# A change to a kernel

A Trainium2 kernel in raw Bass. Each change is traced through the code before it is run; then its result is given, and at the end why.

## The inputs

The reference program's inputs, by name, type and shape:

~~~text
L0_attn_a_x: float32 [16, 256, 128]
L0_attn_a_Wq: float32 [128, 128]
L0_attn_a_bq: float32 [128]
L0_attn_a_Wk: float32 [128, 128]
L0_attn_a_bk: float32 [128]
L0_attn_a_Wv: float32 [128, 128]
L0_attn_a_bv: float32 [128]
L0_attn_a_Wo: float32 [128, 128]
L0_attn_a_bo: float32 [128]
L0_attn_a_rw: float32 [16, 8, 64]
L0_attn_b_Wq: float32 [128, 128]
L0_attn_b_bq: float32 [128]
L0_attn_b_Wk: float32 [128, 128]
L0_attn_b_bk: float32 [128]
L0_attn_b_Wv: float32 [128, 128]
L0_attn_b_bv: float32 [128]
L0_attn_b_Wo: float32 [128, 128]
L0_attn_b_bo: float32 [128]
L0_ffn_wqkv: float32 [2, 128, 1536]
L0_ffn_q_scale: float32 [2, 64]
L0_ffn_k_scale: float32 [2, 64]
L0_ffn_wo: float32 [2, 512, 128]
L0_ffn_ln_g: float32 [2, 128]
L0_ffn_ln_b: float32 [2, 128]
L0_ffn_w1: float32 [2, 128, 682]
L0_ffn_b1: float32 [2, 682]
L0_ffn_w2: float32 [2, 341, 128]
L0_ffn_b2: float32 [2, 128]
~~~

## The kernel

This version passes the check below. Parts that the changes do not touch are left out, as marked.

~~~python
from contextlib import ExitStack, contextmanager
import numpy as np
import concourse.bass as bass
from concourse import mybir
F32 = mybir.dt.float32
F32R = mybir.dt.float32r
BF16 = mybir.dt.bfloat16
ACT = mybir.ActivationFunctionType
ALU = mybir.AluOpType
AX = mybir.AxisListType
P = 128
SEQS, SEQ, DIM = 16, 256, 128
TOK = SEQS * SEQ
PAIR = 2 * SEQ
PAIRS = TOK // PAIR
DEPTH = 2
HEADS, DH, WINDOW = 8, 64, 64
INNER = HEADS * DH
CHUNKS = INNER // P
HID = int(DIM * 4 * 2 / 3)
# ... lines 21 to 26 left out
def rotary_tables():
    half = np.arange(0, DH, 2, dtype=np.float64)
# ... lines 29 to 56 left out
def load_block(nc, K):
    with nc.Block() as block:
        @block.sync
        def _(sp):
            sp.dma_start(K.ident[:], K.d["c_ident"]).then_inc(K.s.const_in, 16)
            sp.dma_start(K.tok[:], K.d["L0_attn_a_x"].rearrange("b (u p) c -> p (b u) c", p=P)).then_inc(K.s.x_in, 16)
            sp.dma_start(K.rot[:], K.d["c_rot"]).then_inc(K.s.const_in, 16)
            sp.dma_start(K.rsum[:, 0, 0, 0:2 * P], K.d["c_mask"]).then_inc(K.s.const_in, 16)
            sp.dma_start(K.mean_w[:], K.d["c_mean"]).then_inc(K.s.const_in, 16)
            sp.dma_start(K.cent_w[:], K.d["c_cent"]).then_inc(K.s.const_in, 16)
            sp.wait_ge(K.s.const_in, 16 * 5)
        @block.gpsimd
        def _(pool):
            for semaphore in K.s.primed:
                pool.sem_inc(semaphore, 1)
            pool.memset(K.eps[:], EPS_LN)
            pool.memset(K.ssb[:], SS_BIAS)
            pool.memset(K.rsb[:], float(20.0 * np.log(2.0)))
        @block.tensor
        def _(pe):
            pe.wait_ge(K.s.const_in, 16 * 5)
            pe.wait_ge(K.s.x_in, 16)
            for j in range(PAIRS):
                if j >= 2:
                    pe.wait_ge(K.s.xt_out, j - 1)
                for q in range(4):
                    mm = pe.transpose(K.proj[j % 2][:, q * P:(q + 1) * P], K.tok[:, 4 * j + q, :], K.ident[:])
                mm.then_inc(K.s.xt_done, 1)
        @block.vector
        def _(dve):
            dve.wait_ge(K.s.const_in, 16 * 5)
            dve.tensor_copy(K.mask[:], K.rsum[:, 0, 0, 0:2 * P])
            dve.tensor_copy(K.identb[:], K.ident[:])
            for j in range(PAIRS):
                dve.wait_ge(K.s.xt_done, j + 1)
                dve.tensor_copy(K.X[:, j * PAIR:(j + 1) * PAIR], K.proj[j % 2][:]).then_inc(K.s.xt_out, 1)
def store_block(nc, K):
    with nc.Block() as block:
        @block.vector
        def _(dve):
            for j in range(PAIRS):
                sl = slice(j * PAIR, (j + 1) * PAIR)
                dve.tensor_tensor(K.X[:, sl], K.X[:, sl], K.Y[:, sl], ALU.add).then_inc(K.s.fin_sum, 1)
            for j in range(PAIRS):
                dve.wait_ge(K.s.fin_t, j + 1)
                dve.tensor_copy(K.tok[:, 4 * j:4 * j + 4, :], K.proj[j % 2][:].rearrange("p (q c) -> p q c", c=P)).then_inc(K.s.fin_out, 1)
        @block.tensor
        def _(pe):
            for j in range(PAIRS):
                pe.wait_ge(K.s.fin_sum, j + 1)
                if j >= 2:
                    pe.wait_ge(K.s.fin_out, j - 1)
                for q in range(4):
                    t0 = j * PAIR + q * P
                    mm = pe.transpose(K.proj[j % 2][:, q * P:(q + 1) * P], K.X[:, t0:t0 + P], K.ident[:])
                mm.then_inc(K.s.fin_t, 1)
        @block.sync
        def _(sp):
            out = K.out.rearrange("b (u p) c -> p (b u) c", p=P)
            for j in range(PAIRS):
                sp.wait_ge(K.s.fin_out, j + 1)
                sp.dma_start(out[:, 4 * j:4 * j + 4, :], K.tok[:, 4 * j:4 * j + 4, :]).then_inc(K.s.stored, 16)
            sp.wait_ge(K.s.stored, 16 * PAIRS)
def norm_block(nc, K, n, add_y=False, shift=False, affine=False, split=False):
    S = K.s
# ... lines 122 to 126 left out
            def _(pool):
                pool.memset(K.lns[:], 0.0)
    with nc.Block() as block:
# ... lines 130 to 151 left out
        def _(pe):
            with pe.Fori(0, HALF_RUN) as i:
                g = n * HALF_RUN + i
                for b in range(2):
                    pe.wait_ge(S.ln_src, 2 * g + b + 1)
                    pe.wait_ge(S.ln_cent, 1 + 2 * g + b)
                    pe.matmul(K.proj[b][:], K.mean_w[:], K.lns[:, b], start=True, stop=True).then_inc(S.ln_mean, 1)
                for b in range(2):
                    pe.wait_ge(S.ln_sq, 2 * g + b + 1)
                    pe.matmul(K.sc[b][:], K.mean_w[:], K.lnq[:, b], start=True, stop=True).then_inc(S.ln_var, 1)
# ... lines 162 to 175 left out
        def _(dve):
            with dve.Fori(0, HALF_RUN) as i:
# ... lines 178 to 185 left out
                for b in range(2):
                    t0 = (i * 2 + b) * PAIR
                    sl = bass.ds(t0, PAIR)
# ... lines 189 to 194 left out
                for b in range(2):
                    if split:
                        t0 = (i * 2 + b) * PAIR
                        sl = bass.ds(t0, PAIR)
# ... lines 199 to 207 left out
    S = K.s
# ... lines 209 to 251 left out
def attention_block(nc, K, n):
    S = K.s
    pt = K.pt
# ... lines 255 to 258 left out
    slot = lambda t: 3 * (t // 2) + 2 * (t % 2)
    with nc.Block() as block:
# ... lines 261 to 283 left out
        def _(pe):
# ... lines 285 to 303 left out
            def scores(i):
# ... lines 305 to 314 left out
                for s in range(2):
                    for w in (1, 0, 3, 2):
                        first = s * SEQ + max(0, w - 1) * WINDOW
                        keys = slice(first, s * SEQ + (w + 1) * WINDOW)
                        rows = slice(s * SEQ + w * WINDOW, s * SEQ + (w + 1) * WINDOW)
                        at = s * SEQ + w // 2 * P
                        for e in range(2):
                            r = slice(e * DH, (e + 1) * DH)
                            mm = pe.matmul(K.sc[e][w % 2 * 64:w % 2 * 64 + 64, at:at + keys.stop - keys.start],
# ... lines 324 to 326 left out
            def turn_probabilities(i):
                for e in range(2):
                    pe.wait_ge(S.f_pn, 2 * TILES * n + 2 * i + e + 1)
                    pe.wait_ge((S.f_tq, S.f_tk)[e], TILES * n + min(i + LEAD, TILES))
                    for k in range(4):
                        mm = pe.transpose(pt[e][:, tokens(k)], K.prob[:, i % 2, e, k], K.ident[:])
                    mm.then_inc(S.f_pt, 1)
            def attend(i):
# ... lines 335 to 343 left out
                for s in range(2):
                    for k, (q0, q1) in enumerate(((0, P), (P, P + 64), (P + 64, SEQ))):
                        for e in range(2):
# ... lines 347 to 349 left out
                            mm = pe.matmul(K.ob[e * DH:(e + 1) * DH, s * SEQ + q0:s * SEQ + q1],
                                           K.v[:, b, 3 * s + k, hc], K.ptb[:, r, e, blk, q], start=True, stop=True)
                mm.then_inc(S.f_pv, 1)
            def turn_tile(i, j, w):
# ... lines 354 to 358 left out
                for c in range(CHUNKS):
                    mm = pe.transpose(pt[w][:, tokens(c)], K.sm[:, j % 2, w, tokens(c)], K.ident[:])
                mm.then_inc((S.f_ttq, S.f_ttk)[w], 1)
            def project(i):
                p, c = divmod(i, 4)
                pe.wait_ge(S.f_ot, TILES * n + i + 1)
                if c == 0 and p >= 1:
                    pe.wait_ge(S.f_y, PAIRS * n + p)
                pe.matmul(K.ss[:], K.wo[:, c], K.ot[:, c], start=(c == 0), stop=(c == CHUNKS - 1)).then_inc(S.f_wo, 1)
# ... lines 368 to 385 left out
        def _(dve):
# ... lines 387 to 408 left out
            def maxima(i):
                for e in range(2):
                    dve.wait_ge(S.f_sc, 2 * TILES * n + 2 * i + e + 1)
                    dve.tensor_reduce(K.nmax[:, e], blocks(K.sc[e][:]), AX.X, ALU.max, negate=True).then_inc(S.f_mx, 1)
# ... lines 413 to 417 left out
            def inverses(i):
                dve.wait_ge(S.f_ex, 2 * TILES * n + 2 * i + 2)
                dve.reciprocal(K.rden[:, i % 2], K.den[:, i % 2]).then_inc(S.f_rd, 1)
# ... lines 421 to 426 left out
            def residual(p):
                sl = slice(p * PAIR, (p + 1) * PAIR)
                dve.wait_ge(S.f_wo, TILES * n + 4 * (p + 1))
                dve.tensor_tensor(K.Y[:, sl], K.ss[:], K.Y[:, sl], ALU.add).then_inc(S.f_y, 1)
# ... lines 431 to 457 left out
        def _(act):
# ... lines 459 to 465 left out
            def exponentials(i):
                r = i % 2
                for e in range(2):
# ... lines 469 to 471 left out
                    for k in range(4):
                        ins = act.activation(K.prob[:, r, e, k], K.sc[e][:, tokens(k)], ACT.Exp,
                                             bias=K.nmax[:, e, k:k + 1], accum_out=K.den[:, r, e, k:k + 1])
# ... lines 475 to 480 left out
            def keep_output(i):
# ... lines 482 to 484 left out
                act.copy(K.ot[:, i % 4], K.ob[:]).then_inc(S.f_ot, 1)
            def keep_values(m):
# ... lines 487 to 490 left out
                act.copy(K.v[:, q % 2, slot(t)], K.ob[:]).then_inc(S.f_ve, 1)
            def inverse_norms(j):
                act.wait_ge(S.f_cl, TILES * n + j + 1)
                act.activation(K.lss[:], K.ssc[:], ACT.Ln, scale=SS_SCALE, bias=K.ssb[:]).then_inc(S.f_ln, 1)
# ... lines 495 to 497 left out
                act.activation(K.rnt[:, j % 2], K.lss[:], ACT.Exp, scale=-0.5, bias=K.rsb[:]).then_inc(S.f_rn, 1)
            def keep_queries(j):
# ... lines 500 to 503 left out
                act.copy(K.qT[:, q % 2, :, tokens(t)], blocks(pt[0][:])).then_inc(S.f_tq, 1)
# ... lines 505 to 521 left out
        def _(pool):
            def normalise(i):
                r = i % 2
                for e in range(2):
                    pool.wait_ge(S.f_rd, TILES * n + i + 1)
                    pool.tensor_tensor(K.prob[:, r, e], K.prob[:, r, e], K.rden[:, r, e].unsqueeze(2).broadcast_to([P, 4, P]),
                                       ALU.mult).then_inc(S.f_pn, 1)
            def sums(j):
                r = j % 2
                for w in range(2):
# ... lines 532 to 534 left out
                    pool.tensor_tensor(K.sm[:, r, w], K.m1[:, r, w], K.m2[:, r, w], ALU.add).then_inc(S.f_sum, 1)
            def scale(j):
                r = j % 2
                for w in (1, 0):
                    pool.wait_ge(S.f_sum, 2 * TILES * n + 2 * j + w + 1)
                    pool.wait_ge(S.f_rn, TILES * n + j + 1)
                    pool.tensor_tensor(heads(K.sm[:, r, w]), heads(K.sm[:, r, w]),
                                       K.rnt[:, r, w * HEADS:(w + 1) * HEADS].unsqueeze(2).broadcast_to([P, HEADS, DH]),
                                       ALU.mult).then_inc(S.f_scl, 1)
            def low_parts(q):
                pool.wait_ge(S.f_hi, PAIRS * n + q + 1)
                pool.tensor_tensor(K.hlo[:, q % 2], K.hs[:, q % 2], K.hhi[:, q % 2].bitcast(F32), ALU.subtract).then_inc(S.f_lo, 1)
# ... lines 547 to 557 left out
def mlp_block(nc, K, n):
    S = K.s
# ... lines 560 to 564 left out
    with nc.Block() as block:
        @block.sync
        def _(sp):
            for k, (p0, p1) in enumerate(SHIFTS):
                c0, c1 = p0 * PAIR, p1 * PAIR
                sp.dma_start(K.shifted[0:64, c0:c1], K.Y[0:64, c0:c1]).then_inc(S.g_h[k], 16)
                sp.dma_start(K.shifted[64:128, c0:c1].rearrange("p (s t) -> p s t", t=SEQ)[:, :, 1:SEQ],
                             K.Y[64:128, c0:c1].rearrange("p (s t) -> p s t", t=SEQ)[:, :, 0:SEQ - 1]).then_inc(S.g_h[k], 16)
        @block.gpsimd
        def _(pool):
            pool.memset(K.shifted[64:128].rearrange("p (s t) -> p s t", t=SEQ)[:, :, 0:1], 0.0).then_inc(S.g_z, 1)
        @block.tensor
        def _(pe):
# ... lines 578 to 591 left out
            def up(x):
# ... lines 593 to 597 left out
                for side in (1, 0):
                    bank = (K.proj if side else K.sc)[x % 2]
# ... lines 600 to 603 left out
                    lo = side * HID + h0
                    pe.matmul(bank[0:hn, :], K.w1_hi[:, lo:lo + hn], K.hhi[:, b], start=True, stop=False)
                    pe.matmul(bank[0:hn, :], K.w1_hi[:, lo:lo + hn], K.hlo[:, b], start=False, stop=False)
                    pe.matmul(bank[0:hn, :], K.w1_lo[:, lo:lo + hn], K.hhi[:, b], start=False, stop=True).then_inc(S.up, 1)
            def down(x):
# ... lines 609 to 616 left out
                pe.matmul(K.ob[:], K.w2[0:hn, m], K.u[0:hn, x % 2], start=(m == 0), stop=(m == NM - 1)).then_inc(S.dn, 1)
# ... lines 618 to 629 left out
        def _(act):
# ... lines 631 to 636 left out
            def inverse_root(p):
                act.wait_ge(S.g_var, PAIRS * n + p + 1)
                act.activation(K.lnl[:, p % 2], var[p % 2][:], ACT.Ln, bias=K.eps[:]).then_inc(S.g_ln, 1)
# ... lines 640 to 642 left out
                act.activation(K.lnr[:, p % 2], K.lnl[:, p % 2], ACT.Exp, scale=-0.5).then_inc(S.g_rs, 1)
            def gelu(x):
# ... lines 645 to 649 left out
                act.activation(K.gl[0:hn, x % 2], K.proj[x % 2][0:hn, :], ACT.Gelu,
                               bias=K.colb[0:hn, 2 * m + 1:2 * m + 2]).then_inc(S.gl, 1)
# ... lines 652 to 660 left out
        def _(dve):
            def normal(p):
                dve.wait_ge(S.g_rs, PAIRS * n + p + 1)
                dve.scalar_tensor_tensor(K.normed[:, pair(p)], cent[p % 4][:], K.colp[:, 0:1], K.lnr[:, p % 2],
                                         ALU.mult, ALU.mult).then_inc(S.g_t, 1)
            def split(p):
# ... lines 667 to 670 left out
                dve.tensor_scalar(K.hhi[:, b], K.normed[:, pair(p)], K.colp[:, 1:2], None, ALU.add).then_inc(S.g_hi, 1)
                dve.wait_ge(S.g_hi, PAIRS * n + p + 1)
                dve.scalar_tensor_tensor(K.hlo[:, b], K.normed[:, pair(p)], K.colp[:, 1:2], K.hhi[:, b].bitcast(F32),
                                         ALU.add, ALU.subtract).then_inc(S.g_lo, 1)
            def gate(x):
# ... lines 676 to 679 left out
                if x >= 2:
                    dve.wait_ge(S.dn, UPS * n + x - 1)
                dve.scalar_tensor_tensor(K.u[0:hn, x % 2], K.sc[x % 2][0:hn, :], K.colb[0:hn, 2 * m:2 * m + 1],
                                         K.gl[0:hn, x % 2], ALU.add, ALU.mult).then_inc(S.u, 1)
            def residual(p):
                dve.wait_ge(S.dn, UPS * n + NM * (p + 1))
                dve.scalar_tensor_tensor(K.Y[:, pair(p)], K.ob[:], K.colp[:, 2:3], K.Y[:, pair(p)], ALU.add, ALU.add).then_inc(S.ff_y, 1)
# ... lines 687 to 701 left out
def linear_attention_block(nc, K, A):
    S = K.s
    d = K.d
    maps = (K.proj[0], K.proj[1], K.sc[0], K.sc[1])
    proj, kvt, num, den = K.pt[0], K.pt[1], K.ob, K.ss
    with nc.Block() as block:
        @block.gpsimd
        def _(pool):
            pool.memset(A.bd[:], 0.0).then_inc(S.a_zero, 1)
            pool.memset(A.k2[:], 0.0)
            pool.memset(A.v[:], 1.0)
            pool.memset(A.eps[:], A_EPS)
        @block.sync
        def _(sp):
# ... lines 716 to 719 left out
            sp.dma_start(A.bv[:], d["L0_attn_a_bv"].partition_broadcast(P)).then_inc(S.a_in, 16)
# ... lines 721 to 725 left out
        def _(dve):
            dve.wait_ge(S.a_in, 16 * (9 + A_HEADS))
            dve.tensor_copy(A.w_hi[:], A.w[:, 0:3]).then_inc(S.a_whi, 1)
            dve.wait_ge(S.a_whi, 1)
            dve.tensor_tensor(A.w_lo[:], A.w[:, 0:3], A.w_hi[:].bitcast(F32), ALU.subtract)
    with nc.Block() as block:
        @block.tensor
        def _(pe):
# ... lines 734 to 737 left out
            def query_key(g, w):
                sl = slice(g * PAIR, (g + 1) * PAIR)
# ... lines 740 to 743 left out
                split_product(proj[:], (A.w_hi[:, w], A.w_lo[:, w]), (K.HI[:, sl], K.LO[:, sl])).then_inc(S.a_q, 1)
            def values(g):
                pe.wait_ge(S.a_qk, 2 * g + 2)
                for t in range(4):
                    ts = slice(g * PAIR + t * P, g * PAIR + (t + 1) * P)
                    mm = split_product(proj[:, t * P:(t + 1) * P], (K.HI[:, ts], K.LO[:, ts]), (A.w_hi[:, 2], A.w_lo[:, 2]))
                mm.then_inc(S.a_q, 1)
# ... lines 751 to 770 left out
            def key_values(g, s):
# ... lines 772 to 776 left out
                for r in range(2):
                    for u in range(2):
                        for c in range(4):
                            m, t, at = 2 * c + r, 2 * s + u, (2 * s + r) * P
                            mm = pe.matmul(kvt[32 * c:32 * c + 32, at:at + P], A.v[:, b, t, m], A.kp[:, t, m * P:(m + 1) * P],
                                           start=(u == 0), stop=(u == 1))
                mm.then_inc(S.a_kv, 1)
            def turn(g):
                pe.wait_ge(S.a_kve, g + 1)
                for x in range(4):
                    mm = pe.transpose(kvt[:, x * P:(x + 1) * P], A.kvs[:, x * P:(x + 1) * P], K.ident[:])
                mm.then_inc(S.a_t, 1)
            def attend(g, s):
# ... lines 790 to 796 left out
                for kind, bank in enumerate((num, den)):
                    for r in range(2):
                        for c in range(4):
                            mm = pe.matmul(bank[32 * c:32 * c + 32, s * SEQ:(s + 1) * SEQ], A.k2[:, s, r, 2 * c + kind],
                                           A.qp[:, b, 2 * c + r, s * SEQ:(s + 1) * SEQ], start=(r == 0), stop=(r == 1))
                mm.then_inc(S.a_o, 1)
            def project(g):
                pe.wait_ge(S.a_on, g + 1)
                pe.matmul(num[:], A.w[:, 3], A.on[:], start=True, stop=True).then_inc(S.a_w, 1)
# ... lines 806 to 808 left out
            for g in range(PAIRS + 1):
                now, after, before = g < PAIRS, g + 1 < PAIRS, g >= 1
# ... lines 811 to 837 left out
        def _(act):
            act.preload_act_table_set("natural_log_exp_and_others")
            def keep(g, w):
                act.wait_ge(S.a_q, 3 * g + w + 1)
                if g >= 2:
                    act.wait_ge((S.a_fq, S.a_fk)[w], 8 * (g - 1))
                act.activation((A.q, A.k)[w][:, g % 2], proj[:], ACT.Identity, bias=A.b[:, w:w + 1]).then_inc(S.a_qk, 1)
# ... lines 845 to 853 left out
            def inverse(g):
                act.wait_ge(S.a_o, 2 * g + 2)
                act.activation(A.lnd[:], den[:], ACT.Ln, bias=A.eps[:]).then_inc(S.a_ln, 1)
# ... lines 857 to 859 left out
                act.activation(A.rd[:], A.lnd[:], ACT.Exp, scale=-1.0).then_inc(S.a_rd, 1)
            keep(0, 0)
            keep(0, 1)
            for g in range(PAIRS + 1):
                now, after, before = g < PAIRS, g + 1 < PAIRS, g >= 1
# ... lines 865 to 878 left out
        def _(pool):
            for g in range(PAIRS):
                for x in range(4):
                    a, jp = divmod(x, 2)
                    for kk in range(2):
                        j = 2 * jp + kk
                        part = A.kp[:, 2 * a:2 * a + 2, j * 256:(j + 1) * 256]
                        pool.wait_ge(S.a_kr, 8 * g + 2 * x + kk + 1)
                        pool.tensor_tensor(part, part, A.eps[:].unsqueeze(2).broadcast_to([P, 2, 256]), ALU.add).then_inc(S.a_ke, 1)
        @block.vector
        def _(dve):
            def keep_values(g):
# ... lines 891 to 893 left out
                dve.tensor_tensor(A.v[:, g % 2, :, :, 0:16], proj[:].rearrange("p (t m d) -> p t m d", t=4, d=16),
                                  A.bv[:].rearrange("p (m d) -> p m d", d=16).unsqueeze(1).broadcast_to([P, 4, A_M, 16]),
                                  ALU.add).then_inc(S.a_v, 1)
            def positive(g, x):
                a, jp = divmod(x, 2)
                for kk in range(2):
# ... lines 900 to 903 left out
                    dve.tensor_scalar(A.qp[:, g % 2, m], maps[2 + kk][:], 0.0, A_EPS, ALU.max, ALU.add).then_inc(S.a_qe, 1)
# ... lines 905 to 907 left out
            def select(g):
# ... lines 909 to 911 left out
                for r in range(2):
                    ins = dve.tensor_tensor(A.k2[:, :, r, :, 16 * r:16 * r + 16],
                                            kvt[:].rearrange("p (s r c d) -> p s r c d", s=2, r=2, d=16)[:, :, r],
                                            A.hm[:].unsqueeze(1).unsqueeze(1).broadcast_to([P, 2, A_M, 16]), ALU.mult)
                ins.then_inc(S.a_k2, 1)
            def divide(g):
# ... lines 918 to 920 left out
                dve.tensor_tensor(A.on[:], num[:], A.rd[:], ALU.mult).then_inc(S.a_on, 1)
            def residual(g):
                sl = slice(g * PAIR, (g + 1) * PAIR)
                dve.wait_ge(S.a_w, g + 1)
                dve.scalar_tensor_tensor(K.X[:, sl], num[:], A.b[:, 2:3], K.X[:, sl], ALU.add, ALU.add).then_inc(S.a_x, 1)
            keep_values(0)
            for g in range(PAIRS + 1):
                now, after, before = g < PAIRS, g + 1 < PAIRS, g >= 1
                if now:
                    positive(g, 0)
                if before:
                    select(g - 1)
                if g >= 2:
                    residual(g - 2)
# ... lines 935 to 937 left out
                    positive(g, 3)
                if after:
                    keep_values(g + 1)
                if before:
                    divide(g - 1)
                if now:
                    keep_key_values(g)
            residual(PAIRS - 1)
B_HEADS, B_G, B_DH = 16, 16, 8
B_T = SEQ // B_HEADS
B_ROWS = 2
# ... lines 949 to 962 stand in the diff
            pool.memset(B.rd[:], 0.0)
            pool.memset(B.ks[:].bitcast(F32), 0.0)
        @block.sync
# ... lines 966 to 1079 stand in the diff
            def spread(q):
                pe.wait_ge(S.b_z, q + 1)
                for ah in range(2):
# ... lines 1083 to 1134 stand in the diff
                                            src.unsqueeze(3).broadcast_to([P, 4, 4, B_T]),
# ... lines 1136 to 1188 stand in the diff
        self.x_in = new("x_in")
        self.xt_done = new("xt_done")
        self.xt_out = new("xt_out")
        self.fin_sum = new("fin_sum")
        self.fin_t = new("fin_t")
        self.fin_out = new("fin_out")
        self.stored = new("stored")
        self.ln_src = new("ln_src")
        self.ln_mean = new("ln_mean")
        self.ln_cent = new("ln_cent")
        self.ln_sq = new("ln_sq")
        self.ln_var = new("ln_var")
        self.ln_log = new("ln_log")
        self.ln_rstd = new("ln_rstd")
        self.ln_nrm = new("ln_nrm")
# ... lines 1204 to 1206 left out
        self.w_hi = new("w_hi")
# ... lines 1208 to 1253 left out
        self.dn = new("dn")
# ... lines 1255 to 1267 left out
        self.a_kve = new("a_kve")
        self.a_t = new("a_t")
        self.a_k2 = new("a_k2")
        self.a_o = new("a_o")
        self.a_ln = new("a_ln")
        self.a_rd = new("a_rd")
        self.a_on = new("a_on")
        self.a_w = new("a_w")
        self.a_x = new("a_x")
        self.b_in = new("b_in")
        self.b_whi = new("b_whi")
        self.b_full = new("b_full")
# ... lines 1280 to 1286 stand in the diff
        self.b_ex = new("b_ex")
        self.b_rd = new("b_rd")
        self.b_rc = new("b_rc")
        self.b_rs = new("b_rs")
        self.b_kh = new("b_kh")
        self.b_tr = new("b_tr")
        self.b_mx = new("b_mx")
        self.b_r = new("b_r")
        self.b_z = new("b_z")
# ... lines 1296 to 1303 stand in the diff
    with ExitStack() as ctx:
        def sb(name, shape, dt=F32):
            return ctx.enter_context(nc.sbuf_tensor(f"ffn{rep}_" + name, shape, dt))
        K.wqkv_hi = sb("wqkv_hi", [P, 3, INNER], F32R)
        K.wqkv_lo = sb("wqkv_lo", [P, 3, INNER], F32R)
        K.w1_hi = sb("w1_hi", [P, 6 * P], F32R)[:, 0:2 * HID]
        K.w1_lo = sb("w1_lo", [P, 6 * P], F32R)[:, 0:2 * HID]
        K.wo = sb("wo", [P, CHUNKS, P])
        K.w2 = sb("w2", [P, 3, P])
        K.colb = sb("colb", [P, 6])
        K.cols = sb("cols", [P, 4, DH])
        K.tab = sb("tab", [P, 2, 4, DH])
        K.hhi = sb("hhi", [P, 2, PAIR], F32R)
        K.hlo = sb("hlo", [P, 2, PAIR], F32R)
        K.v = sb("v", [P, 2, 6, INNER])
        K.ss16 = sb("ss16", [P, 2 * HEADS])
        K.ssc = sb("ssc", [P, 2 * HEADS])
        K.lss = sb("lss", [P, 2 * HEADS])
        K.rnt = sb("rnt", [P, 2, 2 * HEADS])
        K.nmax = sb("nmax", [P, 2, 4])
        K.den = sb("den", [P, 2, 2, 4])
        K.rden = sb("rden", [P, 2, 2, 4])
        K.prob = sb("prob", [P, 2, 2, 4, P])
        K.ptb = sb("ptb", [P, 2, 2, 4, P])
        K.ot = sb("ot", [P, CHUNKS, PAIR])
        K.m1, K.m2, K.sm = K.pa, K.pb, K.rsum
        K.sq, K.hs = K.rn[:, 0], K.rn[:, 1]
        K.qT = sb("qT", [P, 2, CHUNKS, PAIR])
        K.kT = sb("kT", [P, 2, CHUNKS, PAIR])
        K.normed, K.shifted = (x[:].rearrange("p b c t -> p (b c t)") for x in (K.qT, K.kT))
        K.stage = K.v[:].rearrange("p a b c -> p (a b c)")
        K.stage1 = K.ot[:].rearrange("p a b -> p (a b)")[:, 0:2 * HID]
        with nc.Block() as block:
            @block.gpsimd
            def _(pool):
                pool.memset(K.hs, 0.0)
        with nc.Fori(0, DEPTH) as l:
# ... lines 1341 to 1344 left out
def linear_attention(nc, K):
    with ExitStack() as ctx:
        def sb(name, shape, dt=F32):
            return ctx.enter_context(nc.sbuf_tensor("linear_" + name, shape, dt))
        A = Bag()
# ... lines 1350 to 1352 left out
        A.bv = sb("bv", [P, P])
        A.hm = sb("hm", [P, 16])
        A.bd = sb("bd", [P, 4 * A_F])
        A.w_hi = sb("w_hi", [P, 3, P], F32R)
        A.w_lo = sb("w_lo", [P, 3, P], F32R)
# ... lines 1358 to 1365 left out
        A.rd = sb("rd", [P, PAIR])
        A.on = sb("on", [P, PAIR])
        linear_attention_block(nc, K, A)
def column_attention(nc, K):
    with ExitStack() as ctx:
        def sb(name, shape, dt=F32):
            return ctx.enter_context(nc.sbuf_tensor("column_" + name, shape, dt))
        B = Bag()
        B.w = sb("w", [P, 4, P])
        B.b = sb("b", [P, 4])
        B.bs = sb("bs", [P, 2])
        B.w_hi = sb("w_hi", [P, 3, P], F32R)
        B.w_lo = sb("w_lo", [P, 3, P], F32R)
        B.full = sb("full", [P, 2, PAIR])
        B.hi = sb("hi", [P, 2, PAIR], F32R)
        B.lo = sb("lo", [P, 2, PAIR], F32R)
        B.qs = sb("qs", [P, 2, B_G, B_RUN], F32R)
        B.ks = sb("ks", [P, 2, B_G, B_RUN], F32R)
        B.kh = sb("kh", [P, 2, B_RUN // B_T, SEQ], F32R)
        B.E = sb("E", [P, 8, 2, SEQ])
        B.nm = sb("nm", [P, 8, 2])
        B.dn = sb("dn", [P, 8, 2])
        B.rd = sb("rd", [P, 4, 4, 2, 4])
        B.r = sb("r", [P, SEQ])
# ... lines 1390 to 1397 stand in the diff
    with nc.sbuf_tensor(stage + "_HI", [P, TOK], F32R) as K.HI, nc.sbuf_tensor(stage + "_LO", [P, TOK], F32R) as K.LO:
        yield
def build(nc, d, out):
    with ExitStack() as ctx:
        K = Bag()
        K.d, K.out = d, out
        K.s = Semaphores(lambda name: ctx.enter_context(nc.semaphore(name)))
        def sb(name, shape, dt=F32):
            return ctx.enter_context(nc.sbuf_tensor(name, shape, dt))
        def ps(name):
            return ctx.enter_context(nc.psum_tensor(name, [P, 512], F32))
        K.X = sb("X", [P, TOK])
        K.Y = sb("Y", [P, TOK])
        K.tok = K.Y[:].rearrange("p (j c) -> p j c", c=P)
        K.ident = sb("ident", [P, P])
        K.identb = sb("identb", [P, P], BF16)
        K.rot = sb("rot", [P, 2, 4, DH])
        K.mask = sb("mask", [P, 2 * P], BF16)
        K.mean_w = sb("mean_w", [P, P])
        K.cent_w = sb("cent_w", [P, P])
        K.eps = sb("eps", [P, 1])
        K.ssb = sb("ssb", [P, 1])
        K.rsb = sb("rsb", [P, 1])
        K.colp = sb("colp", [P, 3])
        K.rn = sb("rn", [P, 2, 2, PAIR])
        K.pa = sb("pa", [P, 2, 2, PAIR])
        K.pb = sb("pb", [P, 2, 2, PAIR])
        K.rsum = sb("rsum", [P, 2, 2, PAIR])
        K.lns, K.lnd, K.lnq, K.lnl, K.lnr, K.lnf, K.lng = (
            K.pa[:, 0], K.pa[:, 1], K.pb[:, 0], K.pb[:, 1], K.rsum[:, 0], K.rsum[:, 1], K.rn[:, 0])
        K.gl = K.pa[:, 0]
        K.u = K.pa[:, 1]
        K.proj = [ps("proj0"), ps("proj1")]
        K.sc = [ps("sc0"), ps("sc1")]
        K.pt = [ps("pt0"), ps("pt1")]
        K.ss, K.ob = ps("ss"), ps("ob")
# ... lines 1434 to 1447 left out
OUT_SHAPE = (SEQS, SEQ, DIM)
def kernel(**inputs):
# ... lines 1450 to 1453 left out
    d = {k: nc.dram_tensor(k, a.shape, mybir.dt.from_np(a.dtype), kind="ExternalInput").ap() for k, a in arrays.items()}
    out = nc.dram_tensor("out", OUT_SHAPE, F32, kind="ExternalOutput").ap()
# ... lines 1456 to 1458 left out
~~~

## The check

Each version is built for the chip and then run in the instruction-level simulator with its race detector on. The run must end, and the outputs must be finite and agree with the reference within bounds. A version can fail by a data race, a semaphore race, a deadlock, NaN or inf, wrong values, a read of memory that it has not written, or a refusal by the build. The simulator fills memory that was never written with NaN and refuses most reads of bytes that still belong to an earlier tile.

## Change 1, to the kernel above

~~~diff
--- before.py
+++ after.py
@@ -949,14 +949,16 @@
 B_RUN = SEQ // B_ROWS
 B_STEP = P // B_ROWS
 B_PER = 4 // B_ROWS
-B_ORDER = (0, 2, 1, 3)
-B_LOADS = 16 * 8 * B_ROWS
+B_HALVES = ((0, 2), (1, 3))
+B_WRITES = 16 * 4 * 4
+B_LOADS = 16 * 10
 B_SCALE = float(np.float32(1.0 / np.sqrt(DIM)))
 def column_attention_block(nc, K, B):
     S = K.s
     d = K.d
     score_banks = (K.proj[0], K.proj[1], K.sc[0], K.sc[1])
     row_banks = (K.ss, K.pt[1])
+    written, loaded = (S.b_out0, S.b_out1), (S.b_ld0, S.b_ld1)
     with nc.Block() as block:
         @block.gpsimd
         def _(pool):
@@ -966,114 +968,120 @@
         def _(sp):
             for k, name in enumerate(("Wq", "Wk", "Wv", "Wo")):
                 sp.dma_start(B.w[:, k], d["L0_attn_b_" + name]).then_inc(S.b_in, 16)
-            for k, name in enumerate(("bq", "bk", "bv", "bo")):
-                sp.dma_start(B.b[:, k:k + 1], d["L0_attn_b_" + name].rearrange("(p o) -> p o", o=1)).then_inc(S.b_in, 16)
+            for k, name in enumerate(("bq", "bk")):
+                for x in range(B_DH):
+                    sp.dma_start(B.b[x * B_G:(x + 1) * B_G, k:k + 1],
+                                 d["L0_attn_b_" + name].rearrange("(g x o) -> x g o", x=B_DH, o=1)[x], allow_slow_non_contiguous=True).then_inc(S.b_in, 16)
+            for k, name in enumerate(("bv", "bo")):
+                sp.dma_start(B.b[:, 2 + k:3 + k], d["L0_attn_b_" + name].rearrange("(p o) -> p o", o=1)).then_inc(S.b_in, 16)
             sp.dma_start(B.sel[:], d["c_sel"]).then_inc(S.b_in, 16)
             sp.dma_start(B.dm[:], d["c_dm"]).then_inc(S.b_in, 16)
         @block.vector
         def _(dve):
-            dve.wait_ge(S.b_in, 16 * 10)
-            dve.tensor_copy(B.w_hi[:], B.w[:, 0:3]).then_inc(S.b_whi, 1)
+            dve.wait_ge(S.b_in, 16 * 24)
+            by_x = lambda w: w.rearrange("p j (x g) -> p j x g", g=B_G)
+            by_g = lambda w: w.rearrange("p j (g x) -> p j x g", x=B_DH)
+            dve.tensor_copy(by_x(B.w_hi[:, 0:2]), by_g(B.w[:, 0:2])).then_inc(S.b_whi, 1)
+            dve.tensor_copy(B.w_hi[:, 2], B.w[:, 2]).then_inc(S.b_whi, 1)
             dve.tensor_scalar(B.bs[:], B.b[:, 0:2], B_SCALE, None, ALU.mult)
-            dve.wait_ge(S.b_whi, 1)
-            dve.tensor_tensor(B.w_lo[:], B.w[:, 0:3], B.w_hi[:].bitcast(F32), ALU.subtract)
-    with nc.Block() as block:
-        @block.tensor
-        def _(pe):
-            with pe.Fori(0, PAIRS) as g:
-                sl = bass.ds(g * PAIR, PAIR)
-                for j in range(3):
-                    bank = (K.proj[0], K.proj[1], K.sc[0])[j]
-                    pe.wait_ge(S.b_full, 1 + 3 * g + j)
-                    pe.matmul(bank[:], B.w_hi[:, j], K.HI[:, sl], start=True, stop=False)
-                    pe.matmul(bank[:], B.w_hi[:, j], K.LO[:, sl], start=False, stop=False)
-                    pe.matmul(bank[:], B.w_lo[:, j], K.HI[:, sl], start=False, stop=True).then_inc(S.b_proj, 1)
-        @block.vector
-        def _(dve):
-            with dve.Fori(0, PAIRS) as g:
-                sl = bass.ds(g * PAIR, PAIR)
-                for j in range(2):
-                    dve.wait_ge(S.b_proj, 3 * g + j + 1)
-                    dve.wait_ge(S.b_lo, 1 + 2 * g + j)
-                    dve.tensor_scalar(B.full[:, j], K.proj[j][:], B_SCALE, B.bs[:, j:j + 1], ALU.mult, ALU.add).then_inc(S.b_full, 1)
-                dve.wait_ge(S.b_proj, 3 * g + 3)
-                dve.tensor_scalar(K.Y[:, sl], K.sc[0][:], B.b[:, 2:3], None, ALU.add).then_inc(S.b_full, 1)
-        @block.scalar
-        def _(act):
-            with act.Fori(0, PAIRS) as g:
-                for j in range(2):
-                    act.wait_ge(S.b_full, 1 + 3 * g + j + 1)
-                    act.wait_ge(S.b_out, 1 + 64 * g)
-                    act.copy(B.hi[:, j], B.full[:, j]).then_inc(S.b_hi, 1)
-        @block.gpsimd
-        def _(pool):
-            with pool.Fori(0, PAIRS) as g:
-                for j in range(2):
-                    pool.wait_ge(S.b_hi, 2 * g + j + 1)
-                    pool.tensor_tensor(B.lo[:, j], B.full[:, j], B.hi[:, j].bitcast(F32), ALU.subtract).then_inc(S.b_lo, 1)
-        @block.sync
-        def _(sp):
-            with sp.Fori(0, PAIRS) as g:
-                sl = bass.ds(g * PAIR, PAIR)
-                for j in range(2):
-                    sp.wait_ge(S.b_lo, 1 + 2 * g + j + 1)
-                    sp.dma_start(B.scr[2 * j, :, sl], B.hi[:, j].bitcast(F32)).then_inc(S.b_out, 16)
-                    sp.dma_start(B.scr[2 * j + 1, :, sl], B.lo[:, j].bitcast(F32)).then_inc(S.b_out, 16)
-            sp.wait_ge(S.b_out, 1 + 64 * PAIRS)
+            dve.wait_ge(S.b_whi, 2)
+            dve.tensor_tensor(by_x(B.w_lo[:, 0:2]), by_g(B.w[:, 0:2]), by_x(B.w_hi[:, 0:2].bitcast(F32)), ALU.subtract)
+            dve.tensor_tensor(B.w_lo[:, 2], B.w[:, 2], B.w_hi[:, 2].bitcast(F32), ALU.subtract)
+    bank = lambda g, j: score_banks[j] if g == 0 else K.ob
     with nc.Block() as block:
         @block.sync
         def _(sp):
-            def load(q, s, landed):
+            def write(g):
+                for j in range(2):
+                    sp.wait_ge(S.b_lo, 2 * g + j + 1)
+                    for k, half in enumerate((B.hi, B.lo)):
+                        for u in range(4):
+                            s, r = divmod(u, 2)
+                            sp.dma_start(B.scr[2 * g + s, r, 2 * j + k].rearrange("x g t -> (x g) t"),
+                                         half[:, j, u * B_RUN:(u + 1) * B_RUN].bitcast(F32)).then_inc(written[g % 2], 16)
+            def load(q):
+                g, s = q // 2, q % 2
+                sp.wait_ge(written[g % 2], B_WRITES * (g // 2 + 1))
+                if q >= 2:
+                    sp.wait_ge(S.b_sc, 16 * (q - 2) + 16)
                 for r in range(B_ROWS):
-                    toks = bass.ds(q * SEQ + r * B_RUN, B_RUN)
-                    for c in range(4):
-                        rows = slice(r * B_STEP + c * B_DH, r * B_STEP + (c + 1) * B_DH)
-                        for dst, part in ((B.qs[rows, s], c % 2), (B.ks[rows, s], 2 + c // 2)):
-                            sp.dma_start(dst.bitcast(F32), B.scr[part, :, toks].rearrange(
-                                "(g x) t -> x g t", x=B_DH)).then_inc(landed, 16)
-            load(0, 0, S.b_ld0)
-            load(1, 1, S.b_ld1)
-            with sp.Fori(0, PAIRS - 1) as i:
-                for s in range(2):
-                    q = 2 * i + s
-                    sp.wait_ge(S.b_sc, 1 + 16 * q + 16)
-                    load(q + 2, s, (S.b_ld0, S.b_ld1)[s])
+                    for tile, at, parts in ((B.ks, 0, (2, 4)), (B.qs, 0, (0, 2)), (B.ks, 2, (2, 4)), (B.qs, 2, (1, 2)), (B.qs, 3, (0, 1))):
+                        rows = slice(r * B_STEP + at * B_DH, r * B_STEP + (at + parts[1] - parts[0]) * B_DH)
+                        sp.dma_start(tile[rows, s].bitcast(F32),
+                                     B.scr[q, r, parts[0]:parts[1]].rearrange("c x g t -> (c x) g t")).then_inc(loaded[s], 16)
+            write(0)
+            load(0)
+            load(1)
+            write(1)
+            for i in range(PAIRS - 1):
+                load(2 * i + 2)
+                if i + 2 < PAIRS:
+                    write(i + 2)
+                load(2 * i + 3)
         @block.gpsimd
         def _(pool):
-            for q in range(SEQS):
+            def parts(g):
+                for j in range(2):
+                    pool.wait_ge(S.b_full, 3 * g + j + 1)
+                    if g >= 1:
+                        pool.wait_ge(written[(g - 1) % 2], B_WRITES * ((g - 1) // 2 + 1))
+                    pool.tensor_copy(B.hi[:, j], B.full[:, j]).then_inc(S.b_hi, 1)
+                    pool.wait_ge(S.b_hi, 2 * g + j + 1)
+                    pool.tensor_tensor(B.lo[:, j], B.full[:, j], B.hi[:, j].bitcast(F32), ALU.subtract).then_inc(S.b_lo, 1)
+            def reorder(q):
                 s = q % 2
-                pool.wait_ge((S.b_ld0, S.b_ld1)[s], B_LOADS * (q // 2 + 1))
-                pool.wait_ge(S.b_sc, 1 + 16 * max(q - 1, 0))
+                pool.wait_ge(loaded[s], B_LOADS * (q // 2 + 1))
+                if q >= 2:
+                    pool.wait_ge(S.b_sc, 16 * (q - 2) + 16)
                 pool.tensor_copy(B.kh[:, s].rearrange("p a (g t) -> p a g t", t=B_T),
                                  B.ks[:, s].rearrange("p g (a t) -> p a g t", t=B_T)).then_inc(S.b_kh, 1)
+            parts(0)
+            parts(1)
+            reorder(0)
+            reorder(1)
+            for i in range(PAIRS - 1):
+                if i + 2 < PAIRS:
+                    parts(i + 2)
+                reorder(2 * i + 2)
+                reorder(2 * i + 3)
         @block.tensor
         def _(pe):
-            def row_sums(q, s, G):
-                pe.wait_ge(S.b_rd, 4 * q + G + 1)
-                if G == 0 and not (isinstance(q, int) and q == 0):
-                    pe.wait_ge(S.b_rc, q)
-                bank = row_banks[s]
+            def product(g, j):
+                sl = slice(g * PAIR, (g + 1) * PAIR)
+                if 3 * g + j > 3:
+                    pe.wait_ge(S.b_full, 3 * g + j)
+                pe.matmul(bank(g, j)[:], B.w_hi[:, j], K.HI[:, sl], start=True, stop=False)
+                pe.matmul(bank(g, j)[:], B.w_hi[:, j], K.LO[:, sl], start=False, stop=False)
+                pe.matmul(bank(g, j)[:], B.w_lo[:, j], K.HI[:, sl], start=False, stop=True).then_inc(S.b_proj, 1)
+            def scores(q, G, h):
+                if G == 0 and h == 0:
+                    pe.wait_ge(loaded[q % 2], B_LOADS * (q // 2 + 1))
+                    pe.wait_ge(S.b_kh, q + 1)
+                    if q == 0:
+                        pe.wait_ge(S.b_full, 3)
+                for n, c in enumerate(B_HALVES[h]):
+                    r, at = c // B_PER, c % B_PER * 4 + G
+                    rows = slice(r * B_STEP, r * B_STEP + 4 * B_DH)
+                    if q or G:
+                        pe.wait_ge(S.b_ex, 32 * q + 8 * G + 4 * h + 2 * n - 6)
+                    for bt in range(2):
+                        mm = pe.matmul(score_banks[c][:, bt * SEQ:(bt + 1) * SEQ],
+                                       B.kh[rows, q % 2, at, bt * P:(bt + 1) * P],
+                                       B.qs[rows, q % 2, :, at * B_T:(at + 1) * B_T], start=True, stop=True)
+                    mm.then_inc(S.b_sc, 1)
+            def row_sums(q, G, h):
+                pe.wait_ge(S.b_rd, 8 * q + 2 * G + h + 1)
+                if G == 0 and h == 0 and q >= 2:
+                    pe.wait_ge(S.b_rc, q - 1)
                 for bt in range(2):
-                    for c in B_ORDER:
-                        mm = pe.matmul(bank[32 * c:32 * c + 4, 0:SEQ], B.rd[:, G, c, bt], B.E[:, 4 * (G % 2) + c, bt],
+                    for c in B_HALVES[h]:
+                        mm = pe.matmul(row_banks[q % 2][32 * c:32 * c + 4, 0:SEQ], B.rd[:, G, c, bt], B.E[:, 4 * (G % 2) + c, bt],
                                        start=(G == 0 and bt == 0), stop=(G == 3 and bt == 1))
                 mm.then_inc(S.b_rs, 1)
-            def scores(q, s, half, G):
-                if G == 0:
-                    pe.wait_ge((S.b_ld0, S.b_ld1)[s], B_LOADS * (half + 1))
-                    pe.wait_ge(S.b_kh, q + 1)
-                for n, c in enumerate(B_ORDER):
-                    r, at = c // B_PER, c % B_PER * 4 + G
-                    rows = slice(r * B_STEP, r * B_STEP + 4 * B_DH)
-                    pe.wait_ge(S.b_ex, 8 + 32 * q + 8 * G + 2 * n - 6)
-                    for bt in range(2):
-                        mm = pe.matmul(score_banks[c][:, bt * SEQ:(bt + 1) * SEQ],
-                                       B.kh[rows, s, at, bt * P:(bt + 1) * P],
-                                       B.qs[rows, s, :, at * B_T:(at + 1) * B_T], start=True, stop=True)
-                    mm.then_inc(S.b_sc, 1)
             def turn(q):
-                pe.wait_ge(S.b_rc, 1 + q + 1)
-                pe.wait_ge(S.b_o, 1 + q)
+                pe.wait_ge(S.b_rc, q + 1)
+                if q >= 1:
+                    pe.wait_ge(S.b_x, q)
                 for ah in range(2):
                     mm = pe.transpose(K.pt[0][:, ah * P:(ah + 1) * P], B.r[:, ah * P:(ah + 1) * P], K.ident[:])
                 mm.then_inc(S.b_tr, 1)
@@ -1083,52 +1091,63 @@
                     mm = pe.matmul(K.pt[0][:, SEQ:2 * SEQ], B.sel[:, ah], B.z[:, ah], start=(ah == 0), stop=(ah == 1))
                 mm.then_inc(S.b_r, 1)
             def project(q):
-                pe.wait_ge(S.b_o, 1 + q + 1)
-                pe.wait_ge(S.b_x, 1 + q)
-                pe.matmul(K.ob[:, 0:SEQ], B.w[:, 3], B.o, start=True, stop=True).then_inc(S.b_wo, 1)
-            def sequence(q, s, half, after):
-                scores(q, s, half, 0)
-                if after:
-                    row_sums(q - 1, 1 - s, 3)
-                scores(q, s, half, 1)
-                row_sums(q, s, 0)
-                if after:
-                    turn(q - 1)
-                scores(q, s, half, 2)
-                row_sums(q, s, 1)
-                if after:
-                    spread(q - 1)
-                scores(q, s, half, 3)
-                row_sums(q, s, 2)
-                if after:
-                    project(q - 1)
-            sequence(0, 0, 0, False)
-            with pe.Fori(0, PAIRS - 1) as i:
-                for s in (1, 0):
-                    sequence(2 * i + 2 - s, s, i + 1 - s, True)
-            sequence(SEQS - 1, 1, PAIRS - 1, True)
-            row_sums(SEQS - 1, 1, 3)
+                pe.wait_ge(S.b_o, q + 1)
+                pe.matmul(K.pt[0][:, 0:SEQ], B.w[:, 3], B.o[:], start=True, stop=True).then_inc(S.b_wo, 1)
+            for g in range(2):
+                for j in range(3):
+                    product(g, j)
+            for q in range(SEQS):
+                for G in range(4):
+                    before = (q, G - 1) if G else (q - 1, 3)
+                    scores(q, G, 0)
+                    if before[0] >= 0:
+                        row_sums(*before, 0)
+                    scores(q, G, 1)
+                    g = (q + 3) // 2
+                    if 2 <= g < PAIRS:
+                        if q % 2 and G <= 1:
+                            product(g, G)
+                        if q % 2 == 0 and G == 0:
+                            product(g, 2)
+                    if q >= 1 and G >= 1:
+                        (turn, spread, project)[G - 1](q - 1)
+                    if before[0] >= 0:
+                        row_sums(*before, 1)
+            row_sums(SEQS - 1, 3, 0)
+            row_sums(SEQS - 1, 3, 1)
             turn(SEQS - 1)
             spread(SEQS - 1)
             project(SEQS - 1)
         @block.vector
         def _(dve):
-            def maxima(q, G):
-                for n, c in enumerate(B_ORDER):
-                    dve.wait_ge(S.b_sc, 1 + 16 * q + 4 * G + n + 1)
+            def keep(g, j):
+                dve.wait_ge(S.b_proj, 3 * g + j + 1)
+                if j == 2:
+                    dve.tensor_scalar(K.Y[:, g * PAIR:(g + 1) * PAIR], bank(g, j)[:], B.b[:, 2:3], None, ALU.add).then_inc(S.b_full, 1)
+                    return
+                if g >= 1:
+                    dve.wait_ge(S.b_lo, 2 * (g - 1) + j + 1)
+                dve.tensor_scalar(B.full[:, j], bank(g, j)[:], B_SCALE, B.bs[:, j:j + 1], ALU.mult, ALU.add).then_inc(S.b_full, 1)
+            def maxima(q, G, h):
+                for n, c in enumerate(B_HALVES[h]):
+                    dve.wait_ge(S.b_sc, 16 * q + 4 * G + 2 * h + n + 1)
                     dve.tensor_reduce(B.nm[:, 4 * (G % 2) + c], score_banks[c][:].rearrange("p (b a) -> p b a", b=2),
                                       AX.X, ALU.max, negate=True).then_inc(S.b_mx, 1)
-            def inverses(q, G):
-                dve.wait_ge(S.b_ex, 8 + 32 * q + 8 * G + 8)
-                dve.wait_ge(S.b_rs, 1 + 4 * q + G)
-                dve.reciprocal(B.rd[:, G, :, :, G], B.dn[:, 4 * (G % 2):4 * (G % 2) + 4]).then_inc(S.b_rd, 1)
-            def take(q, s):
-                dve.wait_ge(S.b_rs, 2 + 4 * q + 4)
-                dve.wait_ge(S.b_tr, 1 + q)
-                dve.tensor_copy(B.r[:], row_banks[s][:, 0:SEQ]).then_inc(S.b_rc, 1)
+            def inverses(q, G, h):
+                dve.wait_ge(S.b_ex, 32 * q + 8 * G + 4 * h + 4)
+                if q >= 1:
+                    dve.wait_ge(S.b_rs, 8 * (q - 1) + 2 * G + h + 1)
+                k = 4 * (G % 2) + h
+                dve.reciprocal(B.rd[:, G, h:4:2, :, G], B.dn[:, k:k + 3:2]).then_inc(S.b_rd, 1)
+            def take(q):
+                dve.wait_ge(S.b_rs, 8 * q + 8)
+                if q >= 1:
+                    dve.wait_ge(S.b_tr, q)
+                dve.tensor_copy(B.r[:], row_banks[q % 2][:, 0:SEQ]).then_inc(S.b_rc, 1)
             def widen(q):
-                dve.wait_ge(S.b_tr, 1 + q + 1)
-                dve.wait_ge(S.b_r, 1 + q)
+                dve.wait_ge(S.b_tr, q + 1)
+                if q >= 1:
+                    dve.wait_ge(S.b_r, q)
                 for ah in range(2):
                     src = K.pt[0][:, ah * P:(ah + 1) * P].rearrange("p (c k) -> p c k", k=32)[:, :, 0:4]
                     ins = dve.tensor_tensor(B.z[:, ah].rearrange("p (c k t) -> p c k t", c=4, k=4),
@@ -1136,53 +1155,53 @@
                                             B.dm[:].unsqueeze(1).unsqueeze(1).broadcast_to([P, 4, 4, B_T]), ALU.mult)
                 ins.then_inc(S.b_z, 1)
             def weigh(q):
-                dve.wait_ge(S.b_r, 1 + q + 1)
-                dve.wait_ge(S.b_wo, 1 + q)
-                dve.tensor_tensor(B.o, K.pt[0][:, SEQ:2 * SEQ], K.Y[:, bass.ds(q * SEQ, SEQ)], ALU.mult).then_inc(S.b_o, 1)
+                dve.wait_ge(S.b_r, q + 1)
+                dve.wait_ge(S.b_full, 3 * (q // 2) + 3)
+                if q >= 1:
+                    dve.wait_ge(S.b_wo, q)
+                dve.tensor_tensor(B.o[:], K.pt[0][:, SEQ:2 * SEQ], K.Y[:, q * SEQ:(q + 1) * SEQ], ALU.mult).then_inc(S.b_o, 1)
             def residual(q):
-                sl = bass.ds(q * SEQ, SEQ)
-                dve.wait_ge(S.b_wo, 1 + q + 1)
-                dve.scalar_tensor_tensor(K.X[:, sl], K.ob[:, 0:SEQ], B.b[:, 3:4], K.X[:, sl], ALU.add, ALU.add).then_inc(S.b_x, 1)
-            def sequence(q, s, after):
-                maxima(q, 0)
-                if after:
-                    inverses(q - 1, 3)
-                maxima(q, 1)
-                inverses(q, 0)
-                if after:
-                    take(q - 1, 1 - s)
-                maxima(q, 2)
-                inverses(q, 1)
-                if after:
-                    widen(q - 1)
-                maxima(q, 3)
-                inverses(q, 2)
-                if after:
-                    weigh(q - 1)
-                    residual(q - 1)
-            sequence(0, 0, False)
-            with dve.Fori(0, PAIRS - 1) as i:
-                for s in (1, 0):
-                    sequence(2 * i + 2 - s, s, True)
-            sequence(SEQS - 1, 1, True)
-            inverses(SEQS - 1, 3)
-            take(SEQS - 1, 1)
+                sl = slice(q * SEQ, (q + 1) * SEQ)
+                dve.wait_ge(S.b_wo, q + 1)
+                dve.scalar_tensor_tensor(K.X[:, sl], K.pt[0][:, 0:SEQ], B.b[:, 3:4], K.X[:, sl], ALU.add, ALU.add).then_inc(S.b_x, 1)
+            for g in range(2):
+                for j in range(3):
+                    keep(g, j)
+            for q in range(SEQS):
+                for G in range(4):
+                    before = (q, G - 1) if G else (q - 1, 3)
+                    for h in range(2):
+                        if before[0] >= 0:
+                            inverses(*before, h)
+                        maxima(q, G, h)
+                    if q >= 1:
+                        (take, widen, weigh, residual)[G](q - 1)
+                    g = (q + 3) // 2
+                    if 2 <= g < PAIRS:
+                        if q % 2 and G <= 1:
+                            keep(g, G)
+                        if q % 2 == 0 and G == 0:
+                            keep(g, 2)
+            inverses(SEQS - 1, 3, 0)
+            inverses(SEQS - 1, 3, 1)
+            take(SEQS - 1)
             widen(SEQS - 1)
             weigh(SEQS - 1)
             residual(SEQS - 1)
         @block.scalar
         def _(act):
             act.preload_act_table_set("exp_and_others")
-            with act.Fori(0, SEQS) as q:
+            for q in range(SEQS):
                 for G in range(4):
-                    for n, c in enumerate(B_ORDER):
-                        slot = 4 * (G % 2) + c
-                        act.wait_ge(S.b_mx, 16 * q + 4 * G + n + 1)
-                        if n == 0:
-                            act.wait_ge(S.b_rs, 1 + 4 * q + G)
-                        for bt in range(2):
-                            act.activation(B.E[:, slot, bt], score_banks[c][:, bt * SEQ:(bt + 1) * SEQ], ACT.Exp,
-                                           bias=B.nm[:, slot, bt:bt + 1], accum_out=B.dn[:, slot, bt:bt + 1]).then_inc(S.b_ex, 1)
+                    for h in range(2):
+                        for n, c in enumerate(B_HALVES[h]):
+                            slot = 4 * (G % 2) + c
+                            act.wait_ge(S.b_mx, 16 * q + 4 * G + 2 * h + n + 1)
+                            if n == 0 and (q or G >= 2):
+                                act.wait_ge(S.b_rs, 8 * q + 2 * G + h - 3)
+                            for bt in range(2):
+                                act.activation(B.E[:, slot, bt], score_banks[c][:, bt * SEQ:(bt + 1) * SEQ], ACT.Exp,
+                                               bias=B.nm[:, slot, bt:bt + 1], accum_out=B.dn[:, slot, bt:bt + 1]).then_inc(S.b_ex, 1)
 class Semaphores:
     def __init__(self, new):
         self.const_in = new("const_in")
@@ -1280,7 +1299,8 @@
         self.b_proj = new("b_proj")
         self.b_lo = new("b_lo")
         self.b_hi = new("b_hi")
-        self.b_out = new("b_out")
+        self.b_out0 = new("b_out0")
+        self.b_out1 = new("b_out1")
         self.b_ld0 = new("b_ld0")
         self.b_ld1 = new("b_ld1")
         self.b_sc = new("b_sc")
@@ -1296,8 +1316,7 @@
         self.b_o = new("b_o")
         self.b_wo = new("b_wo")
         self.b_x = new("b_x")
-        self.primed = (self.ln_cent, self.ln_nrm, self.b_full, self.b_lo, self.b_out, self.b_sc, self.b_rc,
-                       self.b_tr, self.b_wo, self.b_x, self.b_r, self.b_o, self.b_rs, self.b_rs) + 8 * (self.b_ex,)
+        self.primed = (self.ln_cent, self.ln_nrm)
 class Bag:
     pass
 def ffn(nc, K, rep):
@@ -1390,8 +1409,8 @@
         B.z = sb("z", [P, 2, SEQ])
         B.sel = sb("sel", [P, 2, P])
         B.dm = sb("dm", [P, B_T])
-        B.o = B.full[:, 0, 0:SEQ]
-        B.scr = nc.dram_tensor("qk_parts", [4, P, TOK], F32, kind="Internal").ap()
+        B.o = sb("o", [P, SEQ])
+        B.scr = nc.dram_tensor("qk_parts", [SEQS, B_ROWS, 4, B_DH, B_G, B_RUN], F32, kind="Internal").ap()
         column_attention_block(nc, K, B)
 @contextmanager
 def split_parts(nc, K, stage):
~~~

### Trace

1. Hunks in order.
 - Constants: `B_HALVES`, `B_WRITES = 256`, `B_LOADS = 160`, and tuples `written` and `loaded`.
 - Setup: bq/bk loaded in x-major order, w_hi/w_lo columns permuted, `b_in` and `b_whi` counts.
 - The projection block is removed; its work goes to PE `product`, DVE `keep`, Pool `parts` and SP `write`. Banks are proj0, proj1, sc0, then ob.
 - SP `load`, Pool `reorder`, PE `scores`/`row_sums`/`turn`/`project`, DVE and ACT are unrolled over 16 sequences, with row sums in halves.
 - `b_out` is split in two, priming is dropped, `B.o` becomes a tile, `B.scr` is reshaped.

2. Setup counts. DMAs are 4 + 16 + 2 + 2 = 24, matching `16 * 24`. `b_whi` gets two increments before `wait_ge(S.b_whi, 2)`, so both parts of w_hi have landed before w_lo reads them. The patterns [P,2,8,16] have three free dims, the form `select` already uses in a tensor_tensor.

3. Does the permutation agree end to end? w_hi column x*16+g takes w column g*8+x. Bias partitions `x * B_G` upward take elements g*8+x. Projection partition x*16+g is stored by `"x g t -> (x g) t"`. Token offset u*128 gives s = u//2, r = u%2, that is s*256 + r*128. The layout agrees.

4. Does the new part table still give four products? Stored parts are 0 = q hi, 1 = q lo, 2 = k hi, 3 = k lo. In 8-row steps, ks holds hi, lo, hi, lo and qs holds hi, lo, lo, hi. The products are hi·hi, lo·lo, k hi·q lo and k lo·q hi: all four, once each. Each row half issues five DMAs, so 10 × 16 = 160. Rows r*64 to r*64+31 are covered, which is what `scores` reads. Pool also copies the remaining ks rows, covered by the retained memset.

5. DRAM ordering. `write(g)` issues 2·2·4 = 16 DMAs, 256 increments. `load(0)` waits written[0] ≥ 256; `load(2)` waits written[1] ≥ 256; `load(4)` waits written[0] ≥ 512; `load(14)` waits written[1] ≥ 1024. Can a later write help fill an earlier count? `write(2)` is issued after `load(0)` saw 256, `write(3)` after `load(2)`, and generally `write(i+2)` after `load(2*i)`. Only full totals are waited for; the Trainium skill's DMA page warns that in-flight DMAs sharing a semaphore can fill a partial count.

6. Pool's reuse of hi/lo: `parts(g)` waits the full count of write g-1. The next increments on that semaphore are from write g+1, which needs `b_lo` from the later `parts(g+1)`. The Pool's own read of hi after writing it is held by `wait_ge(S.b_hi, 2 * g + j + 1)`. `keep(g,j)` overwrites full after `b_lo` ≥ 2(g-1)+j+1, past both Pool reads.

7. Load reuse. `load(q)` waits `b_sc` ≥ 16(q-2)+16, all scores of q-2, and these followed `b_kh`, so Pool's ks read is over too. `reorder(q)` takes the same wait before rewriting kh. `loaded[s]` cannot be advanced early, since load q+2 needs scores q, which waited for load q.

8. Projection banks. Products 0, 1, 2 use proj0, proj1, sc0; index 3 uses ob without a wait, following the block boundary. Index 4 waits `b_full` ≥ 4, index 6 waits 6: each waits until the previous ob content is kept. `scores(0,0,0)` waits `b_full` ≥ 3 before reusing the first banks. Later groups: q = 1 gives g = 2 for j = 0, 1; q = 2, G = 0 gives j = 2; the last is q = 12, g = 7. Nothing is skipped.

9. Score banks. The exponentials preceding reuse of (h,n) number 8(4q+G-1)+4h+2n+2 = 32q+8G+4h+2n-6, the printed value. At q=0, G=1, h=0, n=0 this is 2: both halves of bank 0. At q=15, G=3, h=1, n=1 it is 504. DVE maxima precede these exponentials through `b_mx`, so neither reader can collide with PE.

10. E, dn and rd. ACT needs `row_sums` of G-2, same half: count 8q+2(G-2)+h+1 = 8q+2G+h-3. At q=0, G=2, h=0 it is 1; at q=1, G=0, h=0 it is 5, meaning (0,2,0). That row sum followed the inverse reading dn. `dn[:, k:k+3:2]` with k=5 takes slots 5 and 7, matching c = 1, 3 in `rd[:, G, 1:4:2]`; shapes are [P,2,2]. rd reuse waits 8(q-1)+2G+h+1.

11. Does the half split break accumulation? h=0 writes partitions starting at 0 and 64, h=1 those at 32 and 96. On the Trainium skill's PSUM page, first_mm clears bits per bank and quadrant, so each c keeps its own chain, started at G=0, bt=0. Row banks alternate; `row_sums(2,0,0)` waits `b_rc` ≥ 1, take(0). `take` waits `b_rs` ≥ 8q+8.

12. pt[0] now holds turn and project outputs in columns 0:256 and spread in 256:512. Could PE write while DVE reads that bank? turn → b_tr → widen → b_z → spread → b_r → weigh → b_o → project → b_wo → residual → b_x → turn(q+1). Each link is a printed wait. No group is open when another starts. r, z and o are reused behind `b_tr`, `b_r` and `b_wo`.

13. Deadlock trace. Initially keep(1,0) needs b_lo 1 from parts(0), which needs only b_full 1. parts(1) needs write(0), which needs b_lo 2. At q=1, G=0 PE runs scores, row_sums(0,3,0), scores, product(2,0), row_sums(0,3,1); DVE runs inverses and maxima, then take(0) on b_rs 8, then keep(2,0) on b_lo 3. At G=1 product(2,1) needs b_full 7, turn(0) needs b_rc 1: both earlier on DVE. parts(2) then gets b_full 8 and write(2) gets b_lo 6, so load(3) passes before scores(3). At q=3, keep(3,0) needs b_lo 5 from parts(2), already free to run. The tail runs inverses, row sums, take, turn, widen, spread, weigh, project, residual in matching order.

14. Priming: every removed primed unit has its offset removed or its first wait guarded (`if q >= 1`, `if q or G`, `if q >= 2`). `ln_cent` and `ln_nrm` remain. Other blocks' printed lines use no b_ semaphore.

15. Operands and space. Pool touches only full, hi, lo, ks, kh, all SBUF. `B.o` adds 1 KiB to roughly 187 KiB, against about 208. Whether the builder accepts `allow_slow_non_contiguous=True` is not visible.

16. Weighing: no fault was found. The riskiest new access is the reuse of pt[0] columns 0:256 by `project` and then `turn`, closed by `pe.wait_ge(S.b_x, q)`; next is the shared write count, closed by `load` waiting before the next `write`. The forecast is a pass, with remaining doubt on builder rules for the new patterns.

Verdict before the run: it passes the check (chance of passing: 85 in 100).

### Result

The version passed the check. It also gave the right result on a Trainium2 chip.

## Why change 1 passed

A near version failed with a semaphore race:

~~~text
SemaphoreRace: Pool (I-9921) waits for semaphore $201 b_ld0 >= 128, which can be met by SP (I-9489) (incremented it to 16), SP (I-9490) (incremented it to 32), SP (I-9491) (incremented it to 48), SP (I-9492) (incremented it to 64), SP (I-9493) (incremented it to 80), SP (I-9494) (incremented it to 96), SP (I-9495) (incremented it to 112), SP (I-9496) (incremented it to 128) and also by SP (I-9494) (incremented it to 96), SP (I-9495) (incremented it to 112), SP (I-9496) (incremented it to 128), SP (I-9497) (incremented it to 144), SP (I-9498) (incremented it to 160), SP (I-9499) (incremented it to 176), SP (I-9500) (incremented it to 192), SP (I-9501) (incremented it to 208): on hardware the  [cut]
~~~

From that version to this one:

~~~diff
--- before.py
+++ after.py
@@ -952,5 +952,5 @@
 B_HALVES = ((0, 2), (1, 3))
 B_WRITES = 16 * 4 * 4
-B_LOADS = 16 * 8
+B_LOADS = 16 * 10
 B_SCALE = float(np.float32(1.0 / np.sqrt(DIM)))
 def column_attention_block(nc, K, B):
@@ -998,5 +998,5 @@
                         for u in range(4):
                             s, r = divmod(u, 2)
-                            sp.dma_start(B.scr[2 * j + k, 2 * g + s, r].rearrange("x g t -> (x g) t"),
+                            sp.dma_start(B.scr[2 * g + s, r, 2 * j + k].rearrange("x g t -> (x g) t"),
                                          half[:, j, u * B_RUN:(u + 1) * B_RUN].bitcast(F32)).then_inc(written[g % 2], 16)
             def load(q):
@@ -1006,10 +1006,8 @@
                     sp.wait_ge(S.b_sc, 16 * (q - 2) + 16)
                 for r in range(B_ROWS):
-                    for c in range(2):
-                        for part, dst in ((c, (c, c + 2)), (2 + c, (2 * c, 2 * c + 1))):
-                            tile = B.qs if part < 2 else B.ks
-                            for e in dst:
-                                rows = slice(r * B_STEP + e * B_DH, r * B_STEP + (e + 1) * B_DH)
-                                sp.dma_start(tile[rows, s].bitcast(F32), B.scr[part, q, r]).then_inc(loaded[s], 16)
+                    for tile, at, parts in ((B.ks, 0, (2, 4)), (B.qs, 0, (0, 2)), (B.ks, 2, (2, 4)), (B.qs, 2, (1, 2)), (B.qs, 3, (0, 1))):
+                        rows = slice(r * B_STEP + at * B_DH, r * B_STEP + (at + parts[1] - parts[0]) * B_DH)
+                        sp.dma_start(tile[rows, s].bitcast(F32),
+                                     B.scr[q, r, parts[0]:parts[1]].rearrange("c x g t -> (c x) g t")).then_inc(loaded[s], 16)
             write(0)
             load(0)
@@ -1413,5 +1411,5 @@
         B.dm = sb("dm", [P, B_T])
         B.o = sb("o", [P, SEQ])
-        B.scr = nc.dram_tensor("qk_parts", [4, SEQS, B_ROWS, B_DH, B_G, B_RUN], F32, kind="Internal").ap()
+        B.scr = nc.dram_tensor("qk_parts", [SEQS, B_ROWS, 4, B_DH, B_G, B_RUN], F32, kind="Internal").ap()
         column_attention_block(nc, K, B)
 @contextmanager
~~~

Each `load` puts all its DMAs on one semaphore, `loaded[s]`, so a wait proves the load landed only if it asks for the full total. Here each `r` has five `(tile, at, parts)` entries. Two rows give 10 DMAs, 160 counts, and `B_LOADS = 16 * 10` asks for exactly that. Pool's `reorder` and PE's `scores` both wait for it. `load(q + 2)` cannot add counts early: it waits for all 16 `b_sc` counts of sequence q, and those scores followed both waits.

The near version issued 2 × 2 × 2 = 8 DMAs per `r`, 16 per load, 256 counts, against `B_LOADS = 16 * 8` = 128. The message shows this: `b_ld0 >= 128` can be met by I-9489 to I-9496, or with the help of DMAs up to I-9501, the thirteenth, at 208. The waiter is likely `reorder(0)`. The rule comes from the message and from the Trainium skill's DMA page: engines of DMAs in flight finish independently, so a partial total names no particular transfer. By that page Pool or PE could read rows not yet landed on a chip (not run). The new order of `B.scr` lets adjacent parts travel in one DMA; the race itself turns on the count.

The trace in hindsight. The forecast was right. Step 4 decided it, with "10 × 16 = 160" matched to the constant; step 7 added that a later load cannot advance the count. Recounted and holding: 24 setup DMAs, 256 counts per write, totals 512 and 1024, exponential counts 2 and 504, row-sum counts 1 and 5, and 191472 bytes, about 187 KiB, though that total already includes `B.o`, where step 15 adds its 1 KiB on top. Step 15 is false in "Pool touches only full, hi, lo, ks, kh": Pool also runs `pool.memset(B.rd[:], 0.0)`, still SBUF. Step 16 ranked the shared write count but left out the load count, where the near version failed. The result settles step 15's open doubt about `allow_slow_non_contiguous=True` and the builder's rules for the new patterns.

To carry over. When a change regroups DMAs that share one semaphore, recount the DMAs per round from the loops and compare the total with the awaited constant. Then check that each of the next round's increments is ordered after every waiter has passed, or after the increments that the waits count.
